# A change to a kernel

A Trainium2 kernel in Tile for eight cores. Each change is traced through the code before it is run; then its result is given, and at the end why.

## The inputs

From the reference program:

~~~python
kernel_name = 'mk_sandwich_d1_jaxref_r8_5503b9'
~~~

The reference program's inputs, by name, type and shape, before any split over the cores:

~~~text
L0_attn_inputs: bfloat16 [1, 2048, 512]
L0_attn_conv_w: bfloat16 [3, 512, 384]
L0_attn_conv_b: bfloat16 [384]
L0_attn_wq: bfloat16 [128, 16, 64]
L0_attn_bq: bfloat16 [16, 64]
L0_attn_wk: bfloat16 [128, 16, 64]
L0_attn_bk: bfloat16 [16, 64]
L0_attn_wv: bfloat16 [128, 16, 64]
L0_attn_bv: bfloat16 [16, 64]
L0_attn_wo: bfloat16 [16, 64, 128]
L0_attn_bo: bfloat16 [128]
L0_attn_proj_w: bfloat16 [128, 512]
L0_attn_proj_b: bfloat16 [512]
L0_ffn_W: bfloat16 [512, 512]
L0_ffn_b: bfloat16 [512]
L0_ffn_A: bfloat16 [8, 16, 512]
L0_ffn_B: bfloat16 [8, 512, 16]
L0_ffn_router_W: bfloat16 [8, 512]
L0_ffn_router_b: bfloat16 [8]
~~~

## The kernel

This version passes the check below. Lines that stand in the diff are not repeated here, as marked.

~~~python
import numpy as np
import concourse.bass as bass
import concourse.tile as tile
from concourse import mybir
from concourse.libnrt import PhysicalAddress, get_dma_mask_from_physical, logical_to_physical_core_id
BF = mybir.dt.bfloat16
F32 = mybir.dt.float32
ALU = mybir.AluOpType
ACT = mybir.ActivationFunctionType
AX = mybir.AxisListType
N_CORES = 8
L, DM, W, H, DH = 2048, 512, 128, 16, 64
TOK = L // N_CORES
NEG = -8.0e9
EPS = 1e-5
Q_START, Q_END = 107, L - 1
GROUPS = [list(range(N_CORES))]
def input_shard_spec():
    return {}
def route(arm):
    rank = arm.logical % N_CORES
    first = arm.logical - rank
    me = arm.pa.phys
    to = []
    for r in range(N_CORES):
        ph = logical_to_physical_core_id(first + r, arm.node_id_4, trn_type="TRN2")
        pa = PhysicalAddress.from_phys(ph)
        to.append((pa.rid, pa.pnc, get_dma_mask_from_physical(me, ph), get_dma_mask_from_physical(ph, me)))
    return rank, to
def kernel(tc, ins, outs):
    nc = tc.nc
    out = outs[0]
    x_d = ins["L0_attn_inputs"]
    tab = np.zeros((N_CORES, 128, 4), np.float32)
    for r in range(N_CORES):
        for t in range(2):
            g = r * TOK + t * 128 + np.arange(128)
            tab[r, :, t] = ((g >= Q_START) & (g < Q_END)).astype(np.float32)
# ... lines 39 to 47 stand in the diff
        tc.sbuf_pool(name="pp", bufs=4) as ppool,
# ... lines 49 to 83 stand in the diff
        nc.sync.dma_start(out=pw[:], in_=ins["L0_attn_proj_w"][:, :])
# ... lines 85 to 106 stand in the diff
                                base=0, pattern=[[-1, 128]], channel_multiplier=1)
        cmask = sb.tile([128, 4, 128], BF, name="cmask")
# ... lines 109 to 304 stand in the diff
        nc.vector.tensor_tensor(mq[:, 1, :], mps[:], mq[:, 0, :], op=ALU.subtract)
        lps = pso.tile([128, 8], F32, name="lps", tag="o")
        for hl in range(2):
            for c in range(4):
                nc.tensor.matmul(lps[:], mq[:, hl, c:c + 1].to_broadcast([128, 128]), rT[:, c, :],
                                 start=(hl == 0 and c == 0), stop=(hl == 1 and c == 3))
        mine = sb.tile([128, 8], F32, name="mine")
        nc.vector.scalar_tensor_tensor(mine[:], lps[:], 1.0 / (Q_END - Q_START), rb8[:], op0=ALU.mult, op1=ALU.add)
        every = sb.tile([128, 8, 8], F32, name="every")
        allo = [sb.tile([128, 8, DM], BF, name=f"allo{b}") for b in range(2)]
        fin = [sb.tile([128, DM], BF, name=f"fin{b}") for b in range(2)]
        ov = out[0].rearrange("(r t p) d -> t p r d", r=8, t=2)
        with tc.collective(replica_groups=GROUPS, shared_outs=[every[:], allo[0][:], allo[1][:]], sems=3) as cc:
# ... lines 318 to 340 stand in the diff
            nc.vector.tensor_reduce(nm[:], lg[:], axis=AX.X, op=ALU.max, negate=True)
            ex = sb.tile([128, 8], F32, name="ex")
            sm = sb.tile([128, 1], F32, name="sm")
            nc.scalar.activation(ex[:], lg[:], ACT.Exp, bias=nm[:], accum_out=sm[:])
            ex2 = sb.tile([128, 8], F32, name="ex2")
            num = sb.tile([128, 1], F32, name="num")
            nc.vector.scalar_tensor_tensor(ex2[:], ex[:], 1.0, onehot[:], op0=ALU.mult, op1=ALU.mult, accum_out=num[:])
            rsm = sb.tile([128, 1], F32, name="rsm")
            nc.vector.reciprocal(rsm[:], sm[:])
            ts = sb.tile([128, TOK], BF, name="ts")
            for b in range(2):
                bs = slice(b * 128, (b + 1) * 128)
                nc.vector.tensor_scalar(ts[:, bs], tps[:, bs], num[:], rsm[:], op0=ALU.mult, op1=ALU.mult)
            for b in range(2):
# ... lines 355 to 365 stand in the diff
                    for b in range(2):
                        eng = (nc.sync, nc.scalar)[b]
                        eng.dma_start(out=ov[b, :, 0, :], in_=fin[b][:])
                    for b in range(2):
                        eng = (nc.sync, nc.scalar)[b]
                        cc.wait_inc(cc.sems[1 + b], n, acquire=[allo[b][:]])
                        eng.dma_start(out=ov[b, :, 1:8, :], in_=allo[b][:, 1:8, :])
                else:
                    rid, pnc, mask, _ = to[0]
                    for b in range(2):
                        cc.remote_dma(allo[b][:, rank, :], fin[b][:], remote_sem=cc.sems[1 + b], pid=pnc, routing_id=rid, dma_engine_mask=mask)
~~~

## The check

Each version is built for the chip and then run in the instruction-level simulator with its race detector on. The run must end, and the outputs must be finite and agree with the reference within bounds. A version can fail by a data race, a semaphore race, a deadlock, NaN or inf, wrong values, a read of memory that it has not written, or a refusal by the build. The simulator fills memory that was never written with NaN and refuses most reads of bytes that still belong to an earlier tile. Tile gives a tile its slot at its first write; tiles of one tag take their slots in the order in which the code first writes them, while other ready work may be reordered; a deadlock over slots is found when the kernel is built. The race detector takes semaphore waits and drains, with what follows from them, as order. Queue order serves between TensorE's matmuls and transposes, except in the row-tile case below; on another engine it does not order a compute instruction's write after an earlier compute instruction's read, whatever the distance. It also counts as data races, when nothing orders them, two engines on one PSUM bank and 32-partition quadrant, reads included; two matmuls from different row tiles of one tiling mode into one bank and quadrant; and two Pool instructions in which different Q7 cores both read or both write the same 16 partitions, the cores being counted from each operand's start partition. A wait on an engine's compute instruction covers its earlier compute instructions. Most reads of SBUF or PSUM bytes last written under another tensor's name are refused, padding included.

## Change 1, to the kernel above

~~~diff
--- before.py
+++ after.py
@@ -39,9 +39,7 @@
         tab[r, 0, 2] = float(r > 0)
         tab[r, 1, 2] = float(r < N_CORES - 1)
     tab_d = nc.inline_tensor(tab, name="masktab")
-    oh = np.zeros((128, 8), np.float32)
-    oh[np.arange(128), np.arange(128) // 16] = 2.0
-    oh_d = nc.inline_tensor(oh, name="onehot")
+    ET = mybir.EngineType
     with (
         tc.sbuf_pool(name="sb", bufs=1) as sb,
         tc.sbuf_pool(name="wk", bufs=2) as wk,
@@ -49,35 +47,35 @@
         tc.psum_pool(name="psc", bufs=4) as psc,
         tc.psum_pool(name="pso", bufs=2) as pso,
         tc.psum_pool(name="psm", bufs=2) as psm,
+        tc.manual_schedule(engines={ET.PE, ET.DVE, ET.Activation, ET.Pool}),
     ):
+        cw = sb.tile([128, 3, 4, 3 * W], BF, name="cw")
+        cwv = ins["L0_attn_conv_w"].rearrange("k (c p) o -> p k c o", p=128)
+        nc.scalar.dma_start(out=cw[:, 1], in_=cwv[:, 1])
         pid = nc.sync.partition_id()
-        wf = sb.tile([128, 4, DM], BF, name="wf")
-        nc.scalar.dma_start(out=wf[:, 0:2], in_=ins["L0_ffn_W"][0:256, :].rearrange("(c p) d -> p c d", p=128))
+        pid_a = nc.scalar.partition_id()
         xt = sb.tile([128, 2, DM], BF, name="xt")
         for t in range(2):
             nc.sync.dma_start(out=xt[:, t, :], in_=x_d[0, bass.ds(pid * TOK + t * 128, 128), :])
         xh = sb.tile([2, DM], BF, name="xh")
-        nc.sync.dma_start(out=xh[0:1, :], in_=x_d[0, bass.ds((pid * TOK + (L - 1)) % L, 1), :])
-        nc.sync.dma_start(out=xh[1:2, :], in_=x_d[0, bass.ds((pid * TOK + TOK) % L, 1), :])
+        nc.scalar.dma_start(out=xh[0:1, :], in_=x_d[0, bass.ds((pid_a * TOK + (L - 1)) % L, 1), :])
+        nc.scalar.dma_start(out=xh[1:2, :], in_=x_d[0, bass.ds((pid_a * TOK + TOK) % L, 1), :])
+        nc.scalar.dma_start(out=cw[:, 0], in_=cwv[:, 0])
+        nc.scalar.dma_start(out=cw[:, 2], in_=cwv[:, 2])
         mt = sb.tile([128, 4], F32, name="mt")
         nc.sync.dma_start(out=mt[:], in_=tab_d[bass.ds(pid, 1), :, :].rearrange("o p c -> (o p) c"))
-        cw = sb.tile([128, 3, 4, 3 * W], BF, name="cw")
-        cwv = ins["L0_attn_conv_w"].rearrange("k (c p) o -> p k c o", p=128)
-        for k in range(3):
-            nc.scalar.dma_start(out=cw[:, k], in_=cwv[:, k])
-        rows = sb.tile([20, 128], BF, name="rows")
-        nc.sync.dma_start(out=rows[0:3, :], in_=ins["L0_attn_conv_b"].rearrange("(r c) -> r c", c=128))
-        nc.sync.dma_start(out=rows[3:11, :], in_=ins["L0_attn_bq"].rearrange("(j h) e -> j (h e)", h=2))
-        nc.sync.dma_start(out=rows[11:19, :], in_=ins["L0_attn_bk"].rearrange("(j h) e -> j (h e)", h=2))
-        nc.sync.dma_start(out=rows[19:20, :], in_=ins["L0_attn_bo"].rearrange("(r c) -> r c", c=128))
+        rows = sb.tile([28, 128], BF, name="rows")
+        nc.gpsimd.dma_start(out=rows[0:3, :], in_=ins["L0_attn_conv_b"].rearrange("(r c) -> r c", c=128))
+        nc.gpsimd.dma_start(out=rows[3:11, :], in_=ins["L0_attn_bq"].rearrange("(j h) e -> j (h e)", h=2))
+        nc.gpsimd.dma_start(out=rows[11:19, :], in_=ins["L0_attn_bk"].rearrange("(j h) e -> j (h e)", h=2))
+        nc.gpsimd.dma_start(out=rows[19:20, :], in_=ins["L0_attn_bo"].rearrange("(r c) -> r c", c=128))
+        nc.gpsimd.dma_start(out=rows[20:28, :], in_=ins["L0_attn_bv"].rearrange("(j h) e -> j (h e)", h=2))
         wq = sb.tile([128, H * DH], BF, name="wq")
         wk_ = sb.tile([128, H * DH], BF, name="wk_")
         wv = sb.tile([128, H * DH], BF, name="wv")
-        nc.scalar.dma_start(out=wq[:], in_=ins["L0_attn_wq"].rearrange("w h e -> w (h e)"))
-        nc.scalar.dma_start(out=wk_[:], in_=ins["L0_attn_wk"].rearrange("w h e -> w (h e)"))
-        nc.scalar.dma_start(out=wv[:], in_=ins["L0_attn_wv"].rearrange("w h e -> w (h e)"))
-        bvr = sb.tile([8, 128], BF, name="bvr")
-        nc.sync.dma_start(out=bvr[:], in_=ins["L0_attn_bv"].rearrange("(j h) e -> j (h e)", h=2))
+        nc.sync.dma_start(out=wq[:], in_=ins["L0_attn_wq"].rearrange("w h e -> w (h e)"))
+        nc.sync.dma_start(out=wk_[:], in_=ins["L0_attn_wk"].rearrange("w h e -> w (h e)"))
+        nc.sync.dma_start(out=wv[:], in_=ins["L0_attn_wv"].rearrange("w h e -> w (h e)"))
         wo = sb.tile([128, 8, W], BF, name="wo")
         nc.sync.dma_start(out=wo[:], in_=ins["L0_attn_wo"].rearrange("(j h) e d -> (h e) j d", h=2))
         pw = sb.tile([128, DM], BF, name="pw")
@@ -85,22 +83,22 @@
         brow = sb.tile([2, DM], BF, name="brow")
         nc.sync.dma_start(out=brow[0:1, :], in_=ins["L0_attn_proj_b"].rearrange("(r c) -> r c", r=1))
         nc.sync.dma_start(out=brow[1:2, :], in_=ins["L0_ffn_b"].rearrange("(r c) -> r c", r=1))
-        nc.sync.dma_start(out=wf[:, 2:4], in_=ins["L0_ffn_W"][256:512, :].rearrange("(c p) d -> p c d", p=128))
+        wf = sb.tile([128, 4, DM], BF, name="wf")
+        nc.sync.dma_start(out=wf[:], in_=ins["L0_ffn_W"].rearrange("(c p) d -> p c d", p=128))
         af = sb.tile([128, DM], BF, name="af")
         nc.sync.dma_start(out=af[:], in_=ins["L0_ffn_A"].rearrange("e r d -> (e r) d"))
-        bfm = sb.tile([128, 4, 8, 16], BF, name="bfm")
-        for c in range(4):
-            nc.sync.dma_start(out=bfm[:, c], in_=ins["L0_ffn_B"][:, c * 128:(c + 1) * 128, :].rearrange("e p r -> p e r"))
+        bfm = sb.tile([128, 8, 4, 16], BF, name="bfm")
+        nc.sync.dma_start(out=bfm[:].rearrange("p e c r -> p e (c r)"), in_=ins["L0_ffn_B"].rearrange("e (p c) r -> p e (c r)", c=4))
         rw = sb.tile([8, DM], BF, name="rw")
         nc.sync.dma_start(out=rw[:], in_=ins["L0_ffn_router_W"][:, :])
         rb = sb.tile([128, 8], BF, name="rb")
         nc.sync.dma_start(out=rb[:], in_=ins["L0_ffn_router_b"].rearrange("(r c) -> r c", r=1).to_broadcast([128, 8]))
-        onehot = sb.tile([128, 8], F32, name="onehot")
-        nc.sync.dma_start(out=onehot[:], in_=oh_d[:, :])
+        warm = sb.tile([128, 512], BF, name="warm")
+        nc.vector.memset(warm[:], 0.0)
         mhalf = sb.tile([128, 1], F32, name="mhalf")
         nc.vector.memset(mhalf[:], -0.5)
-        epsc = sb.tile([128, 1], F32, name="epsc")
-        nc.vector.memset(epsc[:], EPS)
+        junk = sb.tile([128, 6, DM], BF, name="junk")
+        nc.scalar.activation(junk[0:1, 0, 0:1], mhalf[0:1, :], ACT.Exp)
         ident = sb.tile([128, 128], BF, name="ident")
         nc.gpsimd.memset(ident[:], 0.0)
         nc.gpsimd.affine_select(out=ident[:], in_=ident[:], compare_op=ALU.not_equal, fill=1.0,
@@ -109,196 +107,299 @@
         nc.gpsimd.memset(cmask[:], 0.0)
         nc.gpsimd.affine_select(out=cmask[:], in_=cmask[:], compare_op=ALU.is_ge, fill=NEG,
                                 base=0, pattern=[[0, 4], [-1, 128]], channel_multiplier=1)
-        warm = sb.tile([128, 512], BF, name="warm")
-        nc.vector.memset(warm[:], 0.0)
         negmax = [sb.tile([128, 128], BF, name=f"negmax{u}") for u in range(4)]
         for u in range(4):
             nc.vector.memset(negmax[u][:], 0.0)
         wps = psc.tile([128, 512], F32, name="wps", tag="sc")
-        for i in range(9):
-            nc.tensor.matmul(wps[:], warm[:, 0:128], warm[:], start=True, stop=True)
-        junk = sb.tile([128, 6, DM], BF, name="junk")
-        def rstd_act(ss, n, name):
-            lnv = wk.tile([n, 1], F32, name=name + "l")
-            nc.scalar.activation(lnv[:], ss, ACT.Ln, scale=1.0 / DM, bias=epsc[0:n, :])
+        def spin(n):
+            for _ in range(n):
+                nc.tensor.matmul(wps[:], warm[:, 0:128], warm[:], start=True, stop=True)
+        spin(9)
+        def rstd(ss, n, name):
+            ve = wk.tile([n, 1], F32, name=name + "v")
+            nc.gpsimd.tensor_scalar(ve[:], ss, 1.0 / DM, EPS, op0=ALU.mult, op1=ALU.add)
             r = wk.tile([n, 1], F32, name=name)
-            nc.scalar.activation(r[:], lnv[:], ACT.Exp, scale=-0.5)
+            nc.gpsimd.tensor_tensor(r[:], ve[:], mhalf[0:n, :], op=ALU.pow)
             return r
         xnT = sb.tile([128, 4, TOK + 2], BF, name="xnT")
-        nmean = []
+        nmean, mvs, rs = [], [], []
         for t in range(2):
             st = wk.tile([128, 6], F32, name="st")
             nc.vector.bn_stats(st[:], xt[:, t, :])
             mv = sb.tile([128, 2], F32, name=f"mv{t}")
             nc.vector.bn_aggr(mv[:], st[:])
+            mvs.append(mv)
             ve = wk.tile([128, 1], F32, name="ve")
-            nc.vector.tensor_scalar_add(ve[:], mv[:, 1:2], EPS)
+            nc.gpsimd.tensor_scalar_add(ve[:], mv[:, 1:2], EPS)
             r = wk.tile([128, 1], F32, name="r1")
             nc.gpsimd.tensor_tensor(r[:], ve[:], mhalf[:], op=ALU.pow)
-            xn = wk.tile([128, DM], BF, name="xn")
-            nc.vector.tensor_scalar(xn[:], xt[:, t, :], mv[:, 0:1], r[:], op0=ALU.subtract, op1=ALU.mult)
-            tp = psm.tile([128, 4, 128], BF, name="tp", tag="misc")
-            for c in range(4):
-                nc.tensor.transpose(tp[:, c, :], xn[:, c * 128:(c + 1) * 128], ident[:])
-            nc.vector.tensor_copy(xnT[:, :, 1 + t * 128:129 + t * 128], tp[:])
-            nm = sb.tile([128, 1], F32, name=f"nmean{t}")
-            nc.gpsimd.tensor_scalar_mul(nm[:], mv[:, 0:1], -1.0)
-            nmean.append(nm)
+            rs.append(r)
         hs1 = wk.tile([2, 1], F32, name="hs1")
         nc.scalar.activation(junk[0:2, 0, :], xh[:], ACT.Identity, scale=-1.0 / DM, accum_out=hs1[:])
         hs2 = wk.tile([2, 1], F32, name="hs2")
         nc.scalar.activation(junk[0:2, 1, :], xh[:], ACT.Square, bias=hs1[:], accum_out=hs2[:])
-        rh = rstd_act(hs2[:], 2, "rh")
+        rh = rstd(hs2[:], 2, "rh")
         rh2 = wk.tile([2, 1], F32, name="rh2")
         nc.gpsimd.tensor_tensor(rh2[:], rh[:], mt[0:2, 2:3], op=ALU.mult)
+        for t in range(2):
+            xn = wk.tile([128, DM], BF, name="xn")
+            nc.vector.tensor_scalar(xn[:], xt[:, t, :], mvs[t][:, 0:1], rs[t][:], op0=ALU.subtract, op1=ALU.mult)
+            tp = psm.tile([128, 4, 128], BF, name="tp", tag="misc")
+            for c in range(4):
+                nc.tensor.transpose(tp[:, c, :], xn[:, c * 128:(c + 1) * 128], ident[:])
+            if t == 0:
+                nc.scalar.copy(xnT[:, :, 1:129], tp[:])
+            else:
+                nc.vector.tensor_copy(xnT[:, :, 129:257], tp[:])
+        for t in range(2):
+            nm = sb.tile([128, 1], F32, name=f"nmean{t}")
+            nc.gpsimd.tensor_scalar_mul(nm[:], mvs[t][:, 0:1], -1.0)
+            nmean.append(nm)
         xhn = wk.tile([2, DM], BF, name="xhn")
-        nc.gpsimd.tensor_scalar(xhn[:], xh[:], hs1[:], rh2[:], op0=ALU.add, op1=ALU.mult)
+        nc.vector.tensor_scalar(xhn[:], xh[:], hs1[:], rh2[:], op0=ALU.add, op1=ALU.mult)
+        cps = [psc.tile([128, TOK], F32, name=f"cps{o}", tag="sc") for o in range(3)]
+        def conv(k, o, first, last):
+            for c in range(4):
+                nc.tensor.matmul(cps[o][:], cw[:, k, c, o * W:(o + 1) * W], xnT[:, c, k:k + TOK],
+                                 start=first and c == 0, stop=last and c == 3)
+        for o in range(3):
+            conv(1, o, True, False)
         tph = psm.tile([128, 4, 2], BF, name="tph", tag="misc")
         for c in range(4):
             nc.tensor.transpose(tph[:, c, :], xhn[:, c * 128:(c + 1) * 128], ident[0:2, 0:2])
         nc.vector.tensor_copy(xnT[:, :, 0:TOK + 2:TOK + 1], tph[:])
-        cols = sb.tile([128, 20], F32, name="cols")
-        tpb = psm.tile([128, 20], BF, name="tpb", tag="misc")
-        nc.tensor.transpose(tpb[:], rows[:], ident[0:20, 0:20])
+        cols = sb.tile([128, 28], F32, name="cols")
+        bvT = sb.tile([128, 8], BF, name="bvT")
+        tpb = psm.tile([128, 28], BF, name="tpb", tag="misc")
+        nc.tensor.transpose(tpb[:], rows[:], ident[0:28, 0:28])
         nc.vector.tensor_copy(cols[:], tpb[:])
-        tpv = psm.tile([128, 8], BF, name="tpv", tag="misc")
-        nc.tensor.transpose(tpv[:], bvr[:], ident[0:8, 0:8])
-        bvT = sb.tile([128, 8], BF, name="bvT")
-        nc.vector.tensor_copy(bvT[:], tpv[:])
-        cps = [psc.tile([128, TOK], F32, name=f"cps{o}", tag="sc") for o in range(3)]
-        for k in range(3):
-            for c in range(4):
-                for o in range(3):
-                    nc.tensor.matmul(cps[o][:], cw[:, k, c, o * W:(o + 1) * W], xnT[:, c, k:k + TOK],
-                                     start=(k == 0 and c == 0), stop=(k == 2 and c == 3))
+        nc.vector.tensor_copy(bvT[:], tpb[:, 20:28])
+        for o in range(3):
+            conv(0, o, False, False)
         qT, kT, vT = [sb.tile([128, TOK], BF, name=f"qkv{o}") for o in range(3)]
-        nc.scalar.activation(qT[:], cps[0][:], ACT.Identity, bias=cols[:, 0:1])
-        nc.vector.tensor_scalar_add(kT[:], cps[1][:], cols[:, 1:2])
-        nc.scalar.activation(vT[:], cps[2][:], ACT.Identity, bias=cols[:, 2:3])
+        conv(2, 0, False, True)
+        nc.vector.tensor_scalar_add(qT[:], cps[0][:], cols[:, 0:1])
+        conv(2, 1, False, True)
+        nc.scalar.activation(kT[:], cps[1][:], ACT.Identity, bias=cols[:, 1:2])
+        conv(2, 2, False, True)
         qh = sb.tile([128, 8, TOK], BF, name="qh")
         kh = sb.tile([128, 8, TOK], BF, name="kh")
-        for j in range(8):
-            ps = psc.tile([128, 2, TOK], F32, name="hps", tag="sc")
-            nc.tensor.matmul(ps[:, 0, :], wq[:, j * 128:(j + 1) * 128], qT[:], start=True, stop=True)
-            nc.tensor.matmul(ps[:, 1, :], wk_[:, j * 128:(j + 1) * 128], kT[:], start=True, stop=True)
-            nc.vector.tensor_scalar_add(qh[:, j, :], ps[:, 0, :], cols[:, 3 + j:4 + j])
-            nc.scalar.activation(kh[:, j, :], ps[:, 1, :], ACT.Identity, bias=cols[:, 11 + j:12 + j])
         vh = sb.tile([128, 2, H, DH + 1], BF, name="vh")
         nc.gpsimd.memset(vh[:, :, :, DH:DH + 1], 1.0)
-        for b in range(2):
-            for n in range(2):
-                ps = psc.tile([128, 512], F32, name="vps", tag="sc")
-                nc.tensor.matmul(ps[:], vT[:, b * 128:(b + 1) * 128], wv[:, n * 512:(n + 1) * 512], start=True, stop=True)
-                nc.scalar.copy(vh[:, b, n * 8:n * 8 + 8, 0:DH], ps[:].rearrange("p (h e) -> p h e", e=DH))
-        bops = psm.tile([128, 1], F32, name="bops", tag="misc")
-        for j in range(8):
-            nc.tensor.matmul(bops[:], wo[:, j, :], bvT[:, j:j + 1], start=(j == 0), stop=(j == 7))
-        bo2 = sb.tile([128, 1], F32, name="bo2")
-        nc.vector.tensor_tensor(bo2[:], bops[:], cols[:, 19:20], op=ALU.add)
-        pms = sb.tile([128, 1], F32, name="pms")
-        nc.scalar.activation(junk[:, 2, :], pw[:], ACT.Identity, scale=-1.0 / DM, accum_out=pms[:])
-        pwc = sb.tile([128, DM], BF, name="pwc")
-        nc.gpsimd.tensor_scalar_add(pwc[:], pw[:], pms[:])
-        bms = sb.tile([2, 1], F32, name="bms")
-        nc.scalar.activation(junk[0:2, 3, :], brow[:], ACT.Identity, scale=-1.0 / DM, accum_out=bms[:])
-        browc = sb.tile([2, DM], BF, name="browc")
-        nc.gpsimd.tensor_scalar_add(browc[:], brow[:], bms[:])
+        def heads(i):
+            ps = psc.tile([128, 2, TOK], F32, name="hq", tag="sc")
+            for d in range(2):
+                j = 2 * i + d
+                nc.tensor.matmul(ps[:, d, :], wq[:, j * 128:(j + 1) * 128], qT[:], start=True, stop=True)
+            nc.vector.tensor_tensor(qh[:, 2 * i:2 * i + 2, :], ps[:], cols[:, 3 + 2 * i:5 + 2 * i].unsqueeze(2).to_broadcast([128, 2, TOK]), op=ALU.add)
+            ps = psc.tile([128, 2, TOK], F32, name="hk", tag="sc")
+            for d in range(2):
+                j = 2 * i + d
+                nc.tensor.matmul(ps[:, d, :], wk_[:, j * 128:(j + 1) * 128], kT[:], start=True, stop=True)
+            for d in range(2):
+                j = 2 * i + d
+                nc.scalar.activation(kh[:, j, :], ps[:, d, :], ACT.Identity, bias=cols[:, 11 + j:12 + j])
+        def vheads(b, n):
+            ps = psc.tile([128, 512], F32, name="vps", tag="sc")
+            nc.tensor.matmul(ps[:], vT[:, b * 128:(b + 1) * 128], wv[:, n * 512:(n + 1) * 512], start=True, stop=True)
+            nc.scalar.copy(vh[:, b, n * 8:n * 8 + 8, 0:DH], ps[:].rearrange("p (h e) -> p h e", e=DH))
         oT = sb.tile([128, 8, TOK], BF, name="oT")
-        for b in range(2):
+        onat = [sb.tile([128, 8, 2, 64], BF, name=f"onat{b}") for b in range(2)]
+        nmTs = [sb.tile([128, 128], BF, name=f"nmT{u}") for u in range(4)]
+        pts = {}
+        def scores(u):
+            b, g = divmod(u, 2)
             bs = slice(b * 128, (b + 1) * 128)
-            onat = wk.tile([128, 8, 2, 64], BF, name="onat")
-            for g in range(2):
-                u = b * 2 + g
-                s2 = [psc.tile([128, 4, 128], F32, name=f"s{par}", tag="sc") for par in range(2)]
+            s2 = [psc.tile([128, 4, 128], F32, name=f"s{par}", tag="sc") for par in range(2)]
+            for par in range(2):
+                nc.tensor.matmul(s2[par][:], ident[:], cmask[:], start=True, stop=False)
+            for i in range(4):
                 for par in range(2):
-                    nc.tensor.matmul(s2[par][:], ident[:], cmask[:], start=True, stop=False)
+                    hs = slice(par * 64, par * 64 + 64)
+                    j = g * 4 + i
+                    nc.tensor.matmul(s2[par][:, i, :], qh[hs, j, bs], kh[hs, j, bs], start=False, stop=(i == 3))
+            for par in range(2):
+                nc.vector.tensor_reduce(negmax[u][:, par * 64:par * 64 + 4], s2[par][:], axis=AX.X, op=ALU.max, negate=True)
+        def maxT(u):
+            tpm = psm.tile([128, 128], BF, name="tpm", tag="misc")
+            nc.tensor.transpose(tpm[:], negmax[u][:], ident[:])
+            nc.vector.tensor_copy(nmTs[u][:], tpm[:])
+        def scoresT(u):
+            b, g = divmod(u, 2)
+            bs = slice(b * 128, (b + 1) * 128)
+            s2 = [psc.tile([128, 4, 128], F32, name=f"t{par}", tag="sc") for par in range(2)]
+            for i in range(4):
+                for par in range(2):
+                    hs = slice(par * 64, par * 64 + 64)
+                    j = g * 4 + i
+                    nc.tensor.matmul(s2[par][:, i, :], kh[hs, j, bs], qh[hs, j, bs], start=True, stop=False)
+                    nc.tensor.matmul(s2[par][:, i, :], ident[hs, par * 64 + i:par * 64 + i + 1].to_broadcast([64, 128]), nmTs[u][hs, :],
+                                     start=False, stop=True)
+            for par in range(2):
+                p = ppool.tile([128, 4, 128], BF, name="p")
+                nc.scalar.activation(p[:], s2[par][:], ACT.Exp, scale=0.125)
+                nc.gpsimd.affine_select(out=p[:], in_=p[:], compare_op=ALU.is_ge, fill=0.0,
+                                        base=0, pattern=[[0, 4], [1, 128]], channel_multiplier=-1)
+                pts[u, par] = p
+        def pv(u):
+            b, g = divmod(u, 2)
+            for par in range(2):
+                p = pts[u, par]
+                o = pso.tile([128, 4, 65], F32, name="o")
                 for i in range(4):
-                    for par in range(2):
-                        hs = slice(par * 64, par * 64 + 64)
-                        j = g * 4 + i
-                        nc.tensor.matmul(s2[par][:, i, :], qh[hs, j, bs], kh[hs, j, bs], start=False, stop=(i == 3))
-                for par in range(2):
-                    nc.vector.tensor_reduce(negmax[u][:, par * 64:par * 64 + 4], s2[par][:], axis=AX.X, op=ALU.max, negate=True)
-                tpm = psm.tile([128, 128], BF, name="tpm", tag="misc")
-                nc.tensor.transpose(tpm[:], negmax[u][:], ident[:])
-                nmT = wk.tile([128, 128], BF, name="nmT")
-                nc.vector.tensor_copy(nmT[:], tpm[:])
-                s2 = [psc.tile([128, 4, 128], F32, name=f"t{par}", tag="sc") for par in range(2)]
-                for i in range(4):
-                    for par in range(2):
-                        hs = slice(par * 64, par * 64 + 64)
-                        j = g * 4 + i
-                        nc.tensor.matmul(s2[par][:, i, :], kh[hs, j, bs], qh[hs, j, bs], start=True, stop=False)
-                        nc.tensor.matmul(s2[par][:, i, :], ident[hs, par * 64 + i:par * 64 + i + 1].to_broadcast([64, 128]), nmT[hs, :],
-                                         start=False, stop=True)
-                for par in range(2):
-                    p = ppool.tile([128, 4, 128], BF, name="p")
-                    nc.scalar.activation(p[:], s2[par][:], ACT.Exp, scale=0.125)
-                    nc.gpsimd.affine_select(out=p[:], in_=p[:], compare_op=ALU.is_ge, fill=0.0,
-                                            base=0, pattern=[[0, 4], [1, 128]], channel_multiplier=-1)
-                    o = pso.tile([128, 4, 65], F32, name="o")
-                    for i in range(4):
-                        h = 2 * (g * 4 + i) + par
-                        nc.tensor.matmul(o[:, i, :], p[:, i, :], vh[:, b, h, :], start=True, stop=True)
-                    rec = wk.tile([128, 4], F32, name="rec")
-                    nc.vector.reciprocal(rec[:], o[:, :, 64])
-                    nc.vector.tensor_tensor(onat[:, g * 4:g * 4 + 4, par, :], o[:, :, 0:64], rec[:].unsqueeze(2).to_broadcast([128, 4, 64]), op=ALU.mult)
-                tpo = psm.tile([128, 4, 128], BF, name="tpo", tag="misc")
-                for i in range(4):
-                    nc.tensor.transpose(tpo[:, i, :], onat[:, g * 4 + i].rearrange("p a b -> p (a b)"), ident[:])
-                nc.any.tensor_copy(oT[:, g * 4:g * 4 + 4, bs], tpo[:])
+                    h = 2 * (g * 4 + i) + par
+                    nc.tensor.matmul(o[:, i, :], p[:, i, :], vh[:, b, h, :], start=True, stop=True)
+                rec = wk.tile([128, 4], F32, name="rec")
+                nc.vector.reciprocal(rec[:], o[:, :, 64])
+                nc.vector.tensor_tensor(onat[b][:, g * 4:g * 4 + 4, par, :], o[:, :, 0:64], rec[:].unsqueeze(2).to_broadcast([128, 4, 64]), op=ALU.mult)
+        def outT(u, eng):
+            b, g = divmod(u, 2)
+            bs = slice(b * 128, (b + 1) * 128)
+            tpo = psm.tile([128, 4, 128], BF, name="tpo", tag="misc")
+            for i in range(4):
+                nc.tensor.transpose(tpo[:, i, :], onat[b][:, g * 4 + i].rearrange("p a b -> p (a b)"), ident[:])
+            if eng is nc.scalar:
+                nc.scalar.copy(oT[:, g * 4:g * 4 + 4, bs], tpo[:])
+            else:
+                eng.tensor_copy(oT[:, g * 4:g * 4 + 4, bs], tpo[:])
         fms = sb.tile([128, 5], F32, name="fms")
         fmn = sb.tile([128, 5], F32, name="fmn")
         wfr = sb.tile([128, 5, DM], BF, name="wfr")
         wfT = sb.tile([128, 5, DM], BF, name="wfT")
-        for dc in range(5):
+        def ffn_prep(dc):
             tp = psm.tile([128, 4, 128], BF, name="tpw", tag="misc")
             for oc in range(4):
-                src = wf[:, oc, dc * 128:(dc + 1) * 128] if dc < 4 else bfm[:, oc].rearrange("p e r -> p (e r)")
+                src = wf[:, oc, dc * 128:(dc + 1) * 128] if dc < 4 else bfm[:, :, oc, :]
                 nc.tensor.transpose(tp[:, oc, :], src, ident[:])
-            nc.scalar.activation(wfr[:, dc, :], tp[:].rearrange("p a b -> p (a b)"), ACT.Identity, accum_out=fms[:, dc:dc + 1])
-            nc.gpsimd.tensor_scalar_mul(fmn[:, dc:dc + 1], fms[:, dc:dc + 1], -1.0 / DM)
-            nc.gpsimd.tensor_scalar_add(wfT[:, dc, :], wfr[:, dc, :], fmn[:, dc:dc + 1])
+            if dc < 4:
+                nc.scalar.activation(wfr[:, dc, :], tp[:].rearrange("p a b -> p (a b)"), ACT.Identity, accum_out=fms[:, dc:dc + 1])
+            else:
+                nc.scalar.activation(wfr[:, dc, :].rearrange("p (b a) -> p a b", a=4), tp[:], ACT.Identity, accum_out=fms[:, dc:dc + 1])
+        def ffn_centre(dcs):
+            a, z = dcs[0], dcs[-1] + 1
+            nc.gpsimd.tensor_scalar_mul(fmn[:, a:z], fms[:, a:z], -1.0 / DM)
+            for dc in dcs:
+                nc.vector.tensor_scalar_add(wfT[:, dc, :], wfr[:, dc, :], fmn[:, dc:dc + 1])
         afT = sb.tile([128, 4, 128], BF, name="afT")
-        tp = psm.tile([128, 4, 128], BF, name="tpa", tag="misc")
-        for dc in range(4):
-            nc.tensor.transpose(tp[:, dc, :], af[:, dc * 128:(dc + 1) * 128], ident[:])
-        nc.any.tensor_copy(afT[:], tp[:])
         rT = sb.tile([128, 4, 8], BF, name="rT")
-        tp = psm.tile([128, 4, 8], BF, name="tpr", tag="misc")
-        for c in range(4):
-            nc.tensor.transpose(tp[:, c, :], rw[:, c * 128:(c + 1) * 128], ident[0:8, 0:8])
-        nc.any.tensor_copy(rT[:], tp[:])
-        rb8 = sb.tile([128, 8], F32, name="rb8")
-        nc.gpsimd.tensor_scalar_mul(rb8[:], rb[:], 1.0 / N_CORES)
-        mtb = sb.tile([128, 2], BF, name="mtb")
-        nc.gpsimd.tensor_copy(mtb[:], mt[:, 0:2])
+        def ar_prep():
+            tp = psm.tile([128, 4, 128], BF, name="tpa", tag="misc")
+            for dc in range(4):
+                nc.tensor.transpose(tp[:, dc, :], af[:, dc * 128:(dc + 1) * 128], ident[:])
+            nc.scalar.copy(afT[:], tp[:])
+            tp = psm.tile([128, 4, 8], BF, name="tpr", tag="misc")
+            for c in range(4):
+                nc.tensor.transpose(tp[:, c, :], rw[:, c * 128:(c + 1) * 128], ident[0:8, 0:8])
+            nc.scalar.copy(rT[:], tp[:])
+        bo2 = sb.tile([128, 1], F32, name="bo2")
+        def bo_prep():
+            bops = psm.tile([128, 1], F32, name="bops", tag="misc")
+            for j in range(8):
+                nc.tensor.matmul(bops[:], wo[:, j, :], bvT[:, j:j + 1], start=(j == 0), stop=(j == 7))
+            nc.vector.tensor_tensor(bo2[:], bops[:], cols[:, 19:20], op=ALU.add)
+        pwc = sb.tile([128, DM], BF, name="pwc")
+        browc = sb.tile([2, DM], BF, name="browc")
+        pms = sb.tile([128, 1], F32, name="pms")
+        bms = sb.tile([2, 1], F32, name="bms")
+        def proj_sums():
+            nc.scalar.activation(junk[:, 2, :], pw[:], ACT.Identity, scale=-1.0 / DM, accum_out=pms[:])
+            nc.scalar.activation(junk[0:2, 3, :], brow[:], ACT.Identity, scale=-1.0 / DM, accum_out=bms[:])
+        def proj_centre():
+            nc.vector.tensor_scalar_add(pwc[:], pw[:], pms[:])
+            nc.vector.tensor_scalar_add(browc[:], brow[:], bms[:])
         x1 = sb.tile([128, 2, DM], F32, name="x1")
         xn2T = sb.tile([128, 4, TOK], BF, name="xn2T")
-        xn2s = []
-        for b in range(2):
-            bs = slice(b * 128, (b + 1) * 128)
+        xn2s = [sb.tile([128, DM], BF, name=f"xn2_{b}") for b in range(2)]
+        aTs = [sb.tile([128, 128], BF, name=f"aT{b}") for b in range(2)]
+        sst = [[sb.tile([128, 1], F32, name=f"ss{b}{i}") for i in range(3)] for b in range(2)]
+        ys, r_y, r_2 = {}, {}, {}
+        def wo_mm(b):
             aps = psm.tile([128, 128], F32, name="aps", tag="misc")
             for j in range(8):
-                nc.tensor.matmul(aps[:], wo[:, j, :], oT[:, j, bs], start=(j == 0), stop=(j == 7))
-            aT = wk.tile([128, 128], BF, name="aT")
-            nc.scalar.activation(aT[:], aps[:], ACT.Identity, bias=bo2[:])
-            yps = psc.tile([128, DM], F32, name="yps", tag="sc")
-            nc.tensor.matmul(yps[:], ident[0:2, 0:1].to_broadcast([2, 128]), browc[:], start=True, stop=False)
-            nc.tensor.matmul(yps[:], aT[:], pwc[:], start=False, stop=True)
-            ssy = wk.tile([128, 1], F32, name="ssy")
-            nc.scalar.activation(junk[:, b, :], yps[:], ACT.Square, accum_out=ssy[:])
-            r = rstd_act(ssy[:], 128, "ry")
-            nc.vector.scalar_tensor_tensor(x1[:, b, :], yps[:], r[:], xt[:, b, :], op0=ALU.mult, op1=ALU.add)
-            ss2 = wk.tile([128, 1], F32, name="ss2")
-            nc.scalar.activation(junk[:, 2 + b, :], x1[:, b, :], ACT.Square, bias=nmean[b][:], accum_out=ss2[:])
-            r2 = rstd_act(ss2[:], 128, "r2")
-            xn2 = wk.tile([128, DM], BF, name="xn2")
-            nc.vector.tensor_scalar(xn2[:], x1[:, b, :], nmean[b][:], r2[:], op0=ALU.add, op1=ALU.mult)
-            xn2s.append(xn2)
+                nc.tensor.matmul(aps[:], wo[:, j, :], oT[:, j, b * 128:(b + 1) * 128], start=(j == 0), stop=(j == 7))
+            nc.scalar.activation(aTs[b][:], aps[:], ACT.Identity, bias=bo2[:])
+        def proj(b):
+            ys[b] = psc.tile([128, DM], F32, name="yps", tag="sc")
+            nc.tensor.matmul(ys[b][:], ident[0:2, 0:1].to_broadcast([2, 128]), browc[:], start=True, stop=False)
+            nc.tensor.matmul(ys[b][:], aTs[b][:], pwc[:], start=False, stop=True)
+            nc.scalar.activation(junk[:, b, :], ys[b][:], ACT.Square, accum_out=sst[b][0][:])
+        def y_norm(b):
+            r = rstd(sst[b][0][:], 128, f"ry{b}")
+            nc.vector.scalar_tensor_tensor(x1[:, b, :], ys[b][:], r[:], xt[:, b, :], op0=ALU.mult, op1=ALU.add)
+        def x1_sq(b):
+            nc.scalar.activation(junk[:, 2 + b, :], x1[:, b, :], ACT.Square, bias=nmean[b][:], accum_out=sst[b][1][:])
+        def x1_norm(b):
+            r2 = rstd(sst[b][1][:], 128, f"r2{b}")
+            nc.vector.tensor_scalar(xn2s[b][:], x1[:, b, :], nmean[b][:], r2[:], op0=ALU.add, op1=ALU.mult)
+        def xn2_T(b, eng):
+            tp = psm.tile([128, 4, 128], BF, name="tpx", tag="misc")
+            for c in range(4):
+                nc.tensor.transpose(tp[:, c, :], xn2s[b][:, c * 128:(c + 1) * 128], ident[:])
+            (nc.scalar.copy if eng is nc.scalar else eng.tensor_copy)(xn2T[:, :, b * 128:(b + 1) * 128], tp[:])
+        rb8 = sb.tile([128, 8], F32, name="rb8")
+        mtb = sb.tile([128, 2], BF, name="mtb")
+        onehot = sb.tile([128, 8], F32, name="onehot")
+        def late_consts():
+            nc.gpsimd.tensor_scalar_mul(rb8[:], rb[:], 1.0 / N_CORES)
+            nc.gpsimd.tensor_copy(mtb[:], mt[:, 0:2])
+            nc.gpsimd.memset(onehot[:], 2.0)
+            nc.gpsimd.affine_select(out=onehot[:], in_=onehot[:], compare_op=ALU.is_ge, fill=0.0,
+                                    base=0, pattern=[[-16, 8]], channel_multiplier=1)
+            nc.gpsimd.affine_select(out=onehot[:], in_=onehot[:], compare_op=ALU.is_ge, fill=0.0,
+                                    base=15, pattern=[[16, 8]], channel_multiplier=-1)
+        heads(0)
+        nc.scalar.activation(vT[:], cps[2][:], ACT.Identity, bias=cols[:, 2:3])
+        heads(1)
+        scores(0)
+        heads(2)
+        heads(3)
+        maxT(0)
+        vheads(0, 0)
+        scoresT(0)
+        scores(1)
+        bo_prep()
+        maxT(1)
+        vheads(0, 1)
+        pv(0)
+        scoresT(1)
+        scores(2)
+        outT(0, nc.vector)
+        proj_sums()
+        proj_centre()
+        maxT(2)
+        vheads(1, 0)
+        pv(1)
+        scoresT(2)
+        vheads(1, 1)
+        scores(3)
+        outT(1, nc.scalar)
+        maxT(3)
+        wo_mm(0)
+        pv(2)
+        scoresT(3)
+        proj(0)
+        y_norm(0)
+        ffn_prep(0)
+        outT(2, nc.vector)
+        ffn_prep(1)
+        pv(3)
+        x1_sq(0)
+        x1_norm(0)
+        late_consts()
+        ffn_prep(2)
+        outT(3, nc.vector)
+        wo_mm(1)
+        proj(1)
+        ffn_prep(3)
+        y_norm(1)
+        ffn_prep(4)
+        xn2_T(0, nc.scalar)
+        x1_sq(1)
+        ar_prep()
+        x1_norm(1)
         mps = pso.tile([128, 4], F32, name="mps", tag="o")
-        for c in range(4):
-            for b in range(2):
+        for b in range(2):
+            for c in range(4):
                 nc.tensor.matmul(mps[:, c:c + 1], xn2s[b][:, c * 128:(c + 1) * 128], mtb[:, b:b + 1], start=(b == 0), stop=(b == 1))
         mq = sb.tile([128, 2, 4], BF, name="mq")
         nc.vector.tensor_copy(mq[:, 0, :], mps[:])
@@ -318,23 +419,19 @@
             recv = cc.sems[0]
             cc.remote_dma_broadcast_einops(every[:], mine[:], remote_sem=recv, repeat="R p f -> S p R f")
             cc.wait_inc(recv, 16, acquire=[every[:]])
-            for b in range(2):
-                bs = slice(b * 128, (b + 1) * 128)
-                tp = psm.tile([128, 4, 128], BF, name="tpx", tag="misc")
-                for c in range(4):
-                    nc.tensor.transpose(tp[:, c, :], xn2s[b][:, c * 128:(c + 1) * 128], ident[:])
-                nc.any.tensor_copy(xn2T[:, :, bs], tp[:])
+            ffn_centre(range(5))
+            xn2_T(1, nc.scalar)
             tps = psm.tile([128, TOK], F32, name="tps", tag="misc")
-            for c in range(4):
-                nc.tensor.matmul(tps[:], afT[:, c, :], xn2T[:, c, :], start=(c == 0), stop=(c == 3))
             fps = []
             for b in range(2):
-                bs = slice(b * 128, (b + 1) * 128)
                 f = psc.tile([128, DM], F32, name="fps", tag="sc")
                 nc.tensor.matmul(f[:], ident[0:2, 1:2].to_broadcast([2, 128]), browc[:], start=True, stop=False)
                 for c in range(4):
-                    nc.tensor.matmul(f[:], xn2T[:, c, bs], wfT[:, c, :], start=False, stop=False)
+                    nc.tensor.matmul(f[:], xn2T[:, c, b * 128:(b + 1) * 128], wfT[:, c, :], start=False, stop=False)
                 fps.append(f)
+                if b == 0:
+                    for c in range(4):
+                        nc.tensor.matmul(tps[:], afT[:, c, :], xn2T[:, c, :], start=(c == 0), stop=(c == 3))
             lg = sb.tile([128, 8], F32, name="lg")
             nc.vector.tensor_reduce(lg[:], every[:].rearrange("p r e -> p e r"), axis=AX.X, op=ALU.add)
             nm = sb.tile([128, 1], F32, name="nm")
@@ -355,11 +452,10 @@
                 bs = slice(b * 128, (b + 1) * 128)
                 f = fps[b]
                 nc.tensor.matmul(f[:], ts[:, bs], wfT[:, 4, :], start=False, stop=True)
-                ssf = wk.tile([128, 1], F32, name="ssf")
-                nc.scalar.activation(junk[:, 4 + b, :], f[:], ACT.Square, accum_out=ssf[:])
-                r = rstd_act(ssf[:], 128, "rf")
+                nc.scalar.activation(junk[:, 4 + b, :], f[:], ACT.Square, accum_out=sst[b][2][:])
+                r = rstd(sst[b][2][:], 128, f"rf{b}")
                 nc.vector.scalar_tensor_tensor(fin[b][:], f[:], r[:], x1[:, b, :], op0=ALU.mult, op1=ALU.add)
-            for arm in tc.SwitchCoreId([mybir.EngineType.Pool, mybir.EngineType.SP, mybir.EngineType.Activation], n=256):
+            for arm in tc.SwitchCoreId([ET.Pool, ET.SP, ET.Activation], n=256):
                 rank, to = route(arm)
                 if rank == 0:
                     n = sum(t[3].bit_count() for t in to[1:])
~~~

### Trace

1. Hunks in order.
- Constants: the `oh` inline tensor goes; `ET` arrives.
- Pools: `manual_schedule` on PE, DVE, Activation and Pool.
- Loads: `cw` split into three loads, `xh` moved to the scalar queue with `pid_a`, `rows` grows to 28 partitions on gpsimd, `wf` is one load, `bfm` becomes `[128, 8, 4, 16]`.
- Prologue: `rstd` on Pool replaces the Ln/Exp pair; conv is split by `k`, with tags `sc` (4 slots) and `misc` (2).
- Attention and FFN preparation become functions called in a written order; `nmTs`, `onat`, `aTs`, `xn2s` and `sst` move to `sb`.
- `mps`: the loops over `b` and `c` are exchanged.
- Collective block: `ffn_centre`, `xn2_T(1)`, and `tps` between the two `fps` groups.
- Tail: `rstd` for `rf`.

2. Loads. `rows[20:28, :]` receives `bv` by the `j (h e)` view, so all 28 partitions are written before `nc.tensor.transpose(tpb[:], rows[:], ident[0:28, 0:28])`. `cols` has 28 columns; 3 to 10 are bq, 11 to 18 bk, 19 bo, and `tpb[:, 20:28]` is bv. The halo rows use `pid_a`, a value of the scalar engine, on scalar DMAs. No unwritten byte appears here.

3. Is the new `bfm` layout consistent? `"e (p c) r -> p e (c r)", c=4` puts row 4p+c at partition p. In `ffn_prep(4)`, `tp[:, oc, p]` therefore holds row 4p+oc. The evacuation writes `wfr[:, dc, :].rearrange("p (b a) -> p a b", a=4)`, element 4b+a with a=oc and b=p. That is natural order again. The source `bfm[:, :, oc, :]` is `[128, 8, 16]` with a step of 64 between groups; partitions still come from dim 0, with 128 columns. Whether the transpose builder takes a 3-D stationary view is not shown, so a small doubt remains.

4. Prologue values. `rstd` computes ss/512 + EPS and raises it to -0.5 from `mhalf`, on Pool, all in SBUF and starting at partition 0. `hs1` is minus the mean and `hs2` the squared sum about it. `conv(1, o, True, False)` reads `xnT` columns 1 to 256, written by the two copies; columns 0 and 257 are written from `tph` before `conv(0)` and `conv(2)`. The three `cps` tiles occupy three banks, and each has one start, at k=1, c=0. Accumulation over k=1,0,2 is intact.

5. Can slots lock under written order? `sc`: `wps`, `cps0`, `cps1` and `cps2` fill four slots. `hq` of `heads(0)` can take the slot of `wps`, whose last use is `spin(9)`. `hk` can take that of `cps0` after `qT`. `heads(1)` needs two more; `kT` has read `cps1`, and the `vT` activation that reads `cps2` is written before `heads(1)`. In the middle, `scores(2)` takes two after the Exp activations of `scoresT(1)` were issued. At the end `fps` holds two. `misc`: `tps` is first written after `xn2_T(1)`, which is evacuated at once. `ppool`: `pv(u)` precedes `scoresT(u+1)` in each case, so at most two `p` tiles are live. Every release is earlier in written order, so no cycle forms.

6. Producers before consumers. `scores(0)` uses j=0..3, from `heads(0)` and `heads(1)`; `scores(1)` uses j=4..7, after `heads(3)`. `pv(0)` reads heads 0 to 7 from `vheads(0, 0)`; `pv(1)` reads 8 to 15 from `vheads(0, 1)`; `pv(2)` and `pv(3)` follow `vheads(1, 0)` and `vheads(1, 1)`. `wo_mm(0)` follows `outT(0)` and `outT(1)`; `wo_mm(1)` follows `outT(3)`. `proj(0)` follows `proj_centre()`. All are written under the name read.

7. Row tiles: in `scores` and `scoresT`, `hs` of `par` goes only to `s2[par]`, so each bank receives one 64-row tile. Reuse of a slot waits for the reader. No conflict.

8. `onehot`: memset to 2.0, then kept where p - 16e >= 0 and 15 + 16e - p >= 0, which is e = p // 16. This equals the removed table.

9. Now `mps`, `[128, 4]` F32, in one bank. The lines are `for b in range(2):`, `for c in range(4):`, with `mps[:, c:c + 1]` and `start=(b == 0), stop=(b == 1)`. Does the start of one column touch another column's group? The Trainium skill's PSUM page states that a first matmul clears the written-bits of the whole 2 KiB bank over the quadrants it writes, and leaves the data. By hand:
- b=0, c=0: bits cleared, column 0 written, bit 0 set.
- b=0, c=1: bits cleared again, bit 0 among them; column 1 written, bit 1 set.
- b=0, c=2: only bit 2 remains set.
- b=0, c=3: only bit 3 remains set; the data of columns 0 to 2 is still there.
- b=1, c=0: no start, bit 0 clear, so column 0 is overwritten by the b=1 product and its bit set.
- b=1, c=1 and c=2: the same overwrite.
- b=1, c=3: bit 3 is set, so this one adds.
The old order, c outside, closed each column's pair before the next start and was free of this.

10. Does anything undo it? The next line, `nc.vector.tensor_copy(mq[:, 0, :], mps[:])`, takes the four columns as they stand. Columns 0 to 2, that is 384 of 512 features, lack the first 128 tokens of each core. No read of unwritten data and no race arises: the values are finite, and TensorE order covers the writes.

11. How far does it travel? `mq` feeds `lps`, scaled by `1.0 / (Q_END - Q_START)`, then `mine`, the sum over cores in `lg`, and the Exp that gives `num` and `rsm`. Every core omits its first 128 tokens from the mean over three quarters of the features, so the sum over cores does not restore it. The router weights change, `ts` changes, and so does the last term of `f`. The size depends on the drawn inputs, which are left out; nearly uniform router logits would shrink it. The kernel keeps a high and a low part of this mean in `mq`, which suggests that its precision matters.

12. Remaining places. `f` starts once per bank, and the `tps` matmuls are in another bank; `tps` reads both halves of `xn2T` after `xn2_T(1)`. `ffn_centre(range(5))` has its Pool multiply after the broadcast has been issued, so no core waits for it before sending. `wfT[:, 4, :]` is centred in natural order. `sst[b][2]` is written before `rstd`.

13. Weighing. The lost partial sums in `mps` are certain on every schedule, since PE order is fixed and the bits follow it. By the PSUM page they give finite wrong router means. The 3-D transpose source is a weaker doubt about the build. The remaining uncertainty is whether the error in the router weights exceeds the bounds. The forecast is wrong values.

Verdict before the run: it gives wrong values (chance of passing: 14 in 100).

### Result

The version was refused by the build.

~~~text
AssertionError: matmul: the stationary operand (lhsT) lowers to [[512, 128], [64, 8], [1, 16]], which must be a [K, M] pattern with exactly one free dimension (got 3 dims including the partition dim); slice or rearrange lhsT so its free dims merge (the compiler back end: "RHS AP can only have one free dimension")
~~~

## Trying a fix

Step 3 left this as a doubt. The pattern [[512, 128], [64, 8], [1, 16]] is bfm[:, :, oc, :]: 128 partitions of 512 elements, 8 experts 64 apart, 16 adjacent ranks. The step 64 is 4 times 16, so the two free dims cannot merge, and a stationary operand may have one. Change 1 set this off by laying bfm out as [128, 8, 4, 16]. A repair must make each oc's 128 columns merge into one free dim. Four Pool copies into bfc do that on chip and keep the single load and its 4p+c row order; reordering the load would shorten its runs. The other printed stationary views merge. Step 9's fault in mps would show next, so its start is limited to b=0, c=0, which keeps b outside.

~~~diff
--- before.py
+++ after.py
@@ -89,4 +89,5 @@
         nc.sync.dma_start(out=af[:], in_=ins["L0_ffn_A"].rearrange("e r d -> (e r) d"))
         bfm = sb.tile([128, 8, 4, 16], BF, name="bfm")
+        bfc = sb.tile([128, 4, 8, 16], BF, name="bfc")
         nc.sync.dma_start(out=bfm[:].rearrange("p e c r -> p e (c r)"), in_=ins["L0_ffn_B"].rearrange("e (p c) r -> p e (c r)", c=4))
         rw = sb.tile([8, DM], BF, name="rw")
@@ -270,5 +271,5 @@
             tp = psm.tile([128, 4, 128], BF, name="tpw", tag="misc")
             for oc in range(4):
-                src = wf[:, oc, dc * 128:(dc + 1) * 128] if dc < 4 else bfm[:, :, oc, :]
+                src = wf[:, oc, dc * 128:(dc + 1) * 128] if dc < 4 else bfc[:, oc].rearrange("p e r -> p (e r)")
                 nc.tensor.transpose(tp[:, oc, :], src, ident[:])
             if dc < 4:
@@ -341,4 +342,6 @@
         onehot = sb.tile([128, 8], F32, name="onehot")
         def late_consts():
+            for oc in range(4):
+                nc.gpsimd.tensor_copy(bfc[:, oc], bfm[:, :, oc, :])
             nc.gpsimd.tensor_scalar_mul(rb8[:], rb[:], 1.0 / N_CORES)
             nc.gpsimd.tensor_copy(mtb[:], mt[:, 0:2])
@@ -401,5 +404,5 @@
         for b in range(2):
             for c in range(4):
-                nc.tensor.matmul(mps[:, c:c + 1], xn2s[b][:, c * 128:(c + 1) * 128], mtb[:, b:b + 1], start=(b == 0), stop=(b == 1))
+                nc.tensor.matmul(mps[:, c:c + 1], xn2s[b][:, c * 128:(c + 1) * 128], mtb[:, b:b + 1], start=(b == 0 and c == 0), stop=(b == 1))
         mq = sb.tile([128, 2, 4], BF, name="mq")
         nc.vector.tensor_copy(mq[:, 0, :], mps[:])
~~~

Each bfc[:, oc] is 128 contiguous columns, and late_consts() is written before ffn_prep(4), so the transposes find it written. The new tile costs 1 KiB per partition. In mps the one start clears the bank's bits; columns 1 to 3 then overwrite at b=0, and all four add at b=1. The risks are a rule of the build against columns without their own start, and some later fault that the early refusal hid. Passing is more likely than not. Chance of passing: 73 in 100.

The patched version stopped with an error in the simulator.

~~~text
concourse.bass_interp.WorkerFailure: Worker process crashed during simulation: 1 (exit code 1), 2 (exit code 1), 3 (exit code 1), 4 (exit code 1), 5 (exit code 1), 6 (exit code 1), 7 (exit code 1), 8 (exit code 1)
Worker 1 raised RuntimeError: I-764: start=False matmul into mps_758 outside an open accumulation group in that PSUM bank (none started, already stopped, or the data belongs to another group): missing start=True?
(The other workers' errors are in this exception's `raised`, and on stderr.)
~~~

### A second try, on top of the first

The first fault is gone: the build accepts the bfc view, and the run now stops in the simulator. The mps part of the first patch fell short. It gave four columns one start, at b=0, c=0, while stop=(b == 1) kept one stop for each column. The message refuses a start=False matmul into mps outside an open group. Two matmuls could be meant: b=0, c=1, whose column was never started, or b=1, c=1, after the stop at b=1, c=0; the message does not say which. A start for every column with b outside would bring back step 9's clearing of the bits. A repair must therefore open and close each column's group before the next opens. With c outside and b inside, start=(b == 0) and stop=(b == 1) do so under either reading. Of change 1 only this loop exchange, the fault itself, is undone.

~~~diff
--- before.py
+++ after.py
@@ -402,7 +402,7 @@
         x1_norm(1)
         mps = pso.tile([128, 4], F32, name="mps", tag="o")
-        for b in range(2):
-            for c in range(4):
-                nc.tensor.matmul(mps[:, c:c + 1], xn2s[b][:, c * 128:(c + 1) * 128], mtb[:, b:b + 1], start=(b == 0 and c == 0), stop=(b == 1))
+        for c in range(4):
+            for b in range(2):
+                nc.tensor.matmul(mps[:, c:c + 1], xn2s[b][:, c * 128:(c + 1) * 128], mtb[:, b:b + 1], start=(b == 0), stop=(b == 1))
         mq = sb.tile([128, 2, 4], BF, name="mq")
         nc.vector.tensor_copy(mq[:, 0, :], mps[:])
~~~

Each column is started at b=0 and added to at b=1 before the next start clears the bank's bits, and that clearing leaves finished data alone. This is the order of the version that passed, so the group check and the values of mps should hold. It brings no new tile or count. What remains is a fault in the collective block or the tail, which the stop at mps may still hide. Chance of passing: 85 in 100.

The patched version passed the check.

The run confirms the `bfc` view and the mps loop together; neither was run alone, and the patched version was not run on a chip. The patch cures both faults and gives up the b-outer order. The second try's "A repair must therefore open and close each column's group before the next opens" is stricter than the PSUM rule: with b outside, one `start` at the first matmul and one `stop` at the last give the right sums by the written-bits.

## Why change 1 failed

Two free dims merge only when the outer step equals the inner step times the inner count. The build's message asks this of the stationary operand, and `nc.tensor.transpose` makes its source that operand. Before the change `rearrange("p e r -> p (e r)")` on `[128, 4, 8, 16]` merged into 128 adjacent columns.

For `mps`, the Trainium skill's PSUM page lets only the first matmul issued in a bank and quadrant clear the bits while groups are interleaved. The simulator asks besides that each adding matmul fall in an open group of its bank; c outside had met both.

On a chip. The build refuses this version, so no program exists and nothing reaches a chip.

The trace in hindsight. Step 3 reached the deciding operand, gave its step of 64, and then stopped: "Whether the transpose builder takes a 3-D stationary view is not shown, so a small doubt remains." It looked only at the partition dim and the count of 128 columns. The change had dropped a merging `rearrange`, and 64 against 16 shows that the merge could no longer be made. Step 13 ranked this as the weaker doubt, although a build refusal comes before any wrong value. Step 1 also lists "`cw` split into three loads" as a change, but the old loop `for k in range(3):` already issued three; the change only reorders them, which has no part in the refusal.

Steps 9 and 10 hold by the skill's PSUM page, but the wrong values that they forecast were not run: the build refused first, and the first try had already altered `start`. That try's refusal concerns its own flags, one `start` for the bank and a `stop` for each column; the message does not say which matmul it refused. The patched version opens and closes one column's pair at a time, so neither objection applies.

To carry over. When the layout or the slice of a stationary operand changes, the source of a TensorE transpose included, write the operand as step and count pairs and check that its free dims merge into one (outer step equal to inner step times inner count). A refusal at build ranks before any numeric fault. When accumulations share a PSUM bank, check `start` and `stop` together, matmul by matmul.
